# A change to a kernel

A Trainium2 kernel in Tile for eight cores. Each change is traced through the code before it is run; then its result is given, and at the end why.

## The inputs

From the reference program:

~~~python
kernel_name = 'mk_flamingo_gated_d1_seqx_r4_0bcec6'
~~~

The reference program's inputs, by name, type and shape, before any split over the cores:

~~~text
x: bfloat16 [2, 512, 1024]
ctx_4096: bfloat16 [2, 1024, 1024]
g_xattn: bfloat16 [1]
g_ffn: bfloat16 [1]
L0_xattn_x1_scale: bfloat16 [1]
L0_xattn_x1_zp: bfloat16 [1]
L0_xattn_x2_scale: bfloat16 [1]
L0_xattn_x2_zp: bfloat16 [1]
L0_ffn_W_base: bfloat16 [1024, 1024]
L0_ffn_b_base: bfloat16 [1024]
L0_ffn_W_gate: bfloat16 [8, 1024]
L0_ffn_W_thr: bfloat16 [1024]
L0_ffn_b_thr: bfloat16 [1]
L0_ffn_A_w: bfloat16 [8, 16, 1024]
L0_ffn_B_w: bfloat16 [8, 1024, 16]
~~~

## The kernel

This version passes the check below.

~~~python
from contextlib import ExitStack
import concourse.bass as bass
import concourse.tile as tile
from concourse import mybir
from concourse.masks import make_identity
from concourse.libnrt import (PhysicalAddress, logical_to_physical_core_id, get_dma_mask_from_physical)
F32 = mybir.dt.float32
BF = mybir.dt.bfloat16
U8 = mybir.dt.uint8
ALU = mybir.AluOpType
ACT = mybir.ActivationFunctionType
AX = mybir.AxisListType
ENG = mybir.EngineType
POOL = ENG.Pool
def input_shard_spec():
    return {
        "x": ("core_a", ("core_b", "hbm"), None),
        "ctx_4096": ("core_a", None, "hbm"),
        "L0_ffn_W_base": (("hbm", "core_b"), None),
        "L0_ffn_b_base": ("hbm",),
        "L0_ffn_B_w": (None, "hbm", None),
    }
def peers(arm):
    base = arm.logical - arm.logical % 8
    return arm.logical % 8, [PhysicalAddress.from_phys(logical_to_physical_core_id(base + r, arm.node_id_4))
                             for r in range(8)]
def kernel(tc, ins, outs):
    nc = tc.nc
    V, S, G, T = nc.vector, nc.scalar, nc.gpsimd, nc.tensor
    x, ctx = ins["x"], ins["ctx_4096"]
    W, b = ins["L0_ffn_W_base"], ins["L0_ffn_b_base"]
    Wg, Wt = ins["L0_ffn_W_gate"], ins["L0_ffn_W_thr"]
    A, B = ins["L0_ffn_A_w"], ins["L0_ffn_B_w"]
    out = outs[0]
    D = 1024
    with (
        tc.tile_pool(name="sb", bufs=1) as sb,
        tc.tile_pool(name="ps", bufs=2, space=bass.MemoryType.PSUM) as ps,
        tc.tile_pool(name="pa", bufs=1, space=bass.MemoryType.PSUM) as pa,
    ):
        manual = ExitStack()
        manual.enter_context(tc.manual_schedule(engines={ENG.PE, ENG.DVE, ENG.Activation, ENG.Pool, ENG.SP}))
        def sbt(shape, name, dt=BF):
            return sb.tile(shape, dt, name=name)
        xt = sbt([128, D], "xt")
        scal = sbt([128, 7], "scal")
        ctxt = sbt([128, 8, 512], "ctxt")
        def ld_scal(q, i):
            n = ["L0_xattn_x2_scale", "L0_xattn_x2_zp", "L0_xattn_x1_scale", "L0_xattn_x1_zp",
                 "g_xattn", "g_ffn", "L0_ffn_b_thr"][i]
            q.dma_start(out=scal[:, i:i + 1], in_=ins[n][:].unsqueeze(0).to_broadcast([128, 1]))
        def ld_ctx(k):
            nc.sync.dma_start(out=ctxt[:, 2 * k:2 * k + 2, :],
                              in_=ctx[0, k * 256:(k + 1) * 256, :].rearrange("(c p) d -> p c d", p=128))
        for h in range(2):
            nc.sync.dma_start(out=xt[:, h * 512:(h + 1) * 512], in_=x[0, :, h * 512:(h + 1) * 512])
        ld_ctx(0)
        ld_scal(nc.sync, 2)
        ld_scal(nc.sync, 3)
        for k in range(1, 4):
            ld_ctx(k)
        half = sbt([128, 1], "half", F32)
        V.memset(half[:], -0.5)
        dummy = sbt([128, 1], "dummy", F32)
        S.activation(out=dummy[:], in_=half[:], func=ACT.Tanh)
        apid = nc.scalar.partition_id()
        mine = [((apid // 2) % 2) * 256, 256 - ((apid // 2) % 2) * 256]
        At = sbt([128, D], "At")
        for h, off in enumerate([(apid % 2) * 512, 512 - (apid % 2) * 512]):
            nc.scalar.dma_start(out=At[:, h * 512:(h + 1) * 512],
                                in_=A[:, :, bass.ds(off, 512)].rearrange("e r d -> (e r) d"))
        pid = nc.sync.partition_id()
        quarters = [((pid // 2) % 2) * 256, 256 - ((pid // 2) % 2) * 256]
        offs = [(pid % 2) * 512, 512 - (pid % 2) * 512]
        Gt = sbt([9, D], "Gt")
        Wn = [sbt([128, 2, 512], f"Wn{h}") for h in range(2)]
        Bt = sbt([128, 8, 64], "Bt")
        row = sbt([128, 512], "row")
        def ld_w(h):
            nc.sync.dma_start(out=Wn[h][:], in_=W[:, bass.ds(offs[h], 512)].rearrange("(c p) d -> p c d", p=128))
        ld_w(0)
        for h in range(2):
            sl, src = slice(h * 512, (h + 1) * 512), bass.ds(offs[h], 512)
            nc.sync.dma_start(out=Gt[0:8, sl], in_=Wg[:, src])
            nc.sync.dma_start(out=Gt[8:9, sl], in_=Wt[src].unsqueeze(0))
        xo = [sbt([128, 512], f"xo{s}") for s in range(2)]
        q1T = [sbt([128, 8, 128], f"q1T{s}") for s in range(2)]
        x1 = [[sbt([128, 4, 128], f"x1_{s}{h}") for h in range(2)] for s in range(2)]
        ev = [[sbt([128, 8, 256], f"ev{s}{f}") for f in range(2)] for s in range(2)]
        WT = [[sbt([128, 4, 256], f"WT{f}{h}") for h in range(2)] for f in range(2)]
        shared = [*WT[1], row, xo[0], xo[1], q1T[1], x1[0][1], x1[1][1], *ev[0], *ev[1]]
        ones = sbt([128, 128], "ones")
        V.memset(ones[:], 1.0)
        zrow = sbt([128, 512], "zrow")
        V.memset(zrow[:], 0.0)
        floor = sbt([128, 9], "floor", F32)
        V.memset(floor[:], 0.0)
        V.memset(floor[:, 8:9], 1e-30)
        vv = [sbt([128, 18], f"vv{s}", F32) for s in range(2)]
        for v in vv:
            V.memset(v[:, 8:9], 0.0)
        AT = sbt([128, 8, 139], "AT")
        V.memset(AT[:, :, 137:138], 1.0 / D)
        V.memset(AT[:, :, 138:139], -1.0 / D)
        wsm = sbt([128, 130], "wsm")
        ms = [sbt([128, 128], f"ms{s}") for s in range(2)]
        msT = [sbt([128, 128], f"msT{s}") for s in range(2)]
        for t in (row, wsm, *ms, *msT):
            V.memset(t[:], 0.0)
        invD = sbt([128, 1], "invD")
        V.memset(invD[:], 1.0 / D)
        for i in (0, 1, 4):
            ld_scal(nc.gpsimd, i)
        ident = sbt([128, 128], "ident")
        make_identity(nc, ident[:])
        for i in (5, 6):
            ld_scal(nc.gpsimd, i)
        def bank(name):
            return pa.tile([128, 512], F32, name=name)
        def bank16(name, pool=pa):
            return pool.tile([128, 8, 128], BF, name=name)
        wb = bank("B1")
        def warm(n):
            for _ in range(n):
                T.matmul(wb[:], ones[:], zrow[:], start=True, stop=True)
        with tc.collective(replica_groups=[list(range(8))], shared_outs=[t[:] for t in shared], sems=17) as cc:
            sems = list(cc.sems)
            sx, sq, s10, s11, sw0, sw1, sws = sems[0:7]
            done, done_out = sems[7:9]
            arrivals = {(1, 0): [(sems[9], 0, 2, 16), (sems[10], 2, 4, 32), (sems[11], 4, 8, 32)], (1, 1): [(sems[12], 0, 8, 80)],
                        (0, 0): [(sems[13], 0, 2, 16), (sems[14], 2, 4, 32), (sems[15], 4, 8, 32)], (0, 1): [(sems[16], 0, 8, 80)]}
            def send(pp, me, dst, out_ap, in_ap, sem, local=None):
                cc.remote_dma(out_ap, in_ap, remote_sem=sem, pid=pp[dst].pnc, routing_id=pp[dst].rid,
                              local_sem=local or done,
                              dma_engine_mask=get_dma_mask_from_physical(pp[me].phys, pp[dst].phys))
            def swap(out_ap, in_ap, sem):
                for arm in tc.SwitchCoreId([POOL], n=512):
                    me, pp = peers(arm)
                    send(pp, me, me ^ 1, out_ap, in_ap, sem)
                cc.wait_inc(sem, 16, acquire=[out_ap])
            sc = sbt([128, 16], "sc", F32)
            u1 = sbt([128, D], "u1", U8)
            q1 = sbt([128, D], "q1")
            u2 = sbt([128, 8, 512], "u2", U8)
            q2 = sbt([128, 8, 512], "q2")
            st = sbt([128, 2, 6], "st", F32)
            mv = sbt([128, 8], "mv", F32)
            def p1(e, k, n=1):
                o, i = u2[:, k:k + n, :], ctxt[:, k:k + n, :]
                if e is S:
                    e.activation(out=o, in_=i, func=ACT.Identity, scale=sc[:, 7:8], bias=sc[:, 1:2])
                else:
                    e.tensor_scalar(out=o, in0=i, scalar1=sc[:, 7:8], scalar2=sc[:, 1:2], op0=ALU.mult, op1=ALU.add)
            def p2(e, k, n=1):
                o, i = q2[:, k:k + n, :], u2[:, k:k + n, :]
                if e is S:
                    e.activation(out=o, in_=i, func=ACT.Identity, bias=sc[:, 13:14])
                elif e is G:
                    e.tensor_scalar(out=o, in0=i, scalar1=1.0, scalar2=sc[:, 13:14], op0=ALU.mult, op1=ALU.add)
                else:
                    e.tensor_scalar(out=o, in0=i, scalar1=sc[:, 1:2], scalar2=None, op0=ALU.subtract)
            warm(15)
            for h in range(2):
                V.bn_stats(out=st[:, h, :], in_=xt[:, h * 512:(h + 1) * 512])
            V.bn_aggr(out=mv[:, 0:2], in_=st[:].rearrange("p a b -> p (a b)"))
            V.tensor_scalar_add(out=mv[:, 2:3], in0=mv[:, 1:2], scalar1=1e-5)
            G.tensor_tensor(out=mv[:, 3:4], in0=mv[:, 2:3], in1=half[:], op=ALU.pow)
            V.tensor_copy(out=sc[:, 0:2], in_=scal[:, 0:2])
            V.reciprocal(out=sc[:, 7:8], in_=sc[:, 0:1])
            V.tensor_copy(out=sc[:, 2:4], in_=scal[:, 2:4])
            V.tensor_scalar(out=sc[:, 13:14], in0=sc[:, 1:2], scalar1=-1.0, scalar2=None, op0=ALU.mult)
            V.reciprocal(out=sc[:, 4:5], in_=sc[:, 2:3])
            S.activation(out=sc[:, 9:10], in_=scal[:, 4:5], func=ACT.Tanh)
            p1(S, 0)
            p1(G, 1)
            p2(G, 1)
            V.tensor_tensor(out=mv[:, 4:5], in0=mv[:, 3:4], in1=sc[:, 4:5], op=ALU.mult)
            V.scalar_tensor_tensor(out=mv[:, 6:7], in0=mv[:, 0:1], scalar=mv[:, 4:5], in1=sc[:, 3:4],
                                   op0=ALU.mult, op1=ALU.subtract, reverse1=True)
            V.scalar_tensor_tensor(out=sc[:, 11:12], in0=sc[:, 2:3], scalar=sc[:, 0:1], in1=sc[:, 9:10],
                                   op0=ALU.mult, op1=ALU.mult)
            V.tensor_scalar(out=u1[:, 0:512], in0=xt[:, 0:512], scalar1=mv[:, 4:5], scalar2=mv[:, 6:7],
                            op0=ALU.mult, op1=ALU.add)
            S.activation(out=u1[:, 512:], in_=xt[:, 512:], func=ACT.Identity, scale=mv[:, 4:5], bias=mv[:, 6:7])
            p2(S, 0)
            for arm in tc.SwitchCoreId([POOL], n=512):
                me, pp = peers(arm)
                h = me % 2
                send(pp, me, me ^ 1, xo[1][:], xt[:, (1 - h) * 512:(2 - h) * 512], sx)
                send(pp, me, me, xo[0][:], xt[:, h * 512:(h + 1) * 512], sx)
            cc.wait_inc(sx, 32, acquire=[xo[0][:], xo[1][:]])
            p1(G, 2)
            p1(S, 4, 2)
            P = [[bank(f"{n}{i}") for i in range(2)] for n in "AB"]
            begun = {}
            def mm1(s, k, last=False):
                for m in range(4):
                    l = xo[s][:, m * 128:(m + 1) * 128] if k is None else q2[:, k, m * 128:(m + 1) * 128]
                    r = ident[:] if k is None else q1T[s][:, k, :]
                    T.matmul(P[s][m // 2][:, (m % 2) * 128:(m % 2 + 1) * 128], l, r, start=(s, m // 2) not in begun,
                             stop=last, skip_group_check=True)
                    begun[s, m // 2] = True
            def put_x1(s):
                own, sq_ = [t[:].rearrange("p a b -> p (a b)") for t in (x1[s][0], sqv[s][0])]
                V.tensor_copy(out=own[:, 0:256], in_=P[s][0][:, 0:256])
                S.activation(out=own[:, 256:], in_=P[s][1][:, 0:256], func=ACT.Copy)
                V.tensor_tensor(out=sq_[:, 0:256], in0=own[:, 0:256], in1=own[:, 0:256], op=ALU.mult)
                S.activation(out=sq_[:, 256:], in_=P[s][1][:, 0:256], func=ACT.Square)
            def tps(t, src, n):
                for j in range(8):
                    T.transpose(t[:, j, 0:n], src[:, j * 128:(j + 1) * 128], ident[0:n, 0:n])
            tq = []
            for h in range(2):
                sl = slice(h * 512, (h + 1) * 512)
                V.tensor_scalar(out=q1[:, sl], in0=u1[:, sl], scalar1=sc[:, 3:4], scalar2=sc[:, 11:12],
                                op0=ALU.subtract, op1=ALU.mult)
                t = bank16("tp", ps)
                tq.append(t)
                for j in range(4):
                    T.transpose(t[:, j, :], q1[:, (4 * h + j) * 128:(4 * h + j + 1) * 128], ident[:])
            tA = bank16("HG0")
            tps(tA, At, 128)
            for h in range(2):
                V.tensor_copy(out=q1T[0][:, 4 * h:4 * h + 4, :], in_=tq[h][:, 0:4, :])
            swap(q1T[1][:], q1T[0][:], sq)
            G.memset(Wn[1][0:1, 0, 0:1], 0.0)
            G.memset(Bt[0:1, 0, 0:1], 0.0)
            ld_w(1)
            for f in range(2):
                sl = bass.ds(quarters[f], 256)
                nc.sync.dma_start(out=Bt[64 * f:64 * f + 64], in_=B[:, sl, :].rearrange("e (p c) r -> p e (c r)", c=4))
                nc.sync.dma_start(out=row[1:2, f * 256:(f + 1) * 256], in_=b[sl].unsqueeze(0))
            p1(S, 6)
            p2(S, 6)
            p1(G, 3)
            p2(G, 3)
            p2(V, 2)
            p1(V, 7)
            p2(V, 4)
            p2(V, 5)
            p2(V, 7)
            S.activation(out=AT[:, :, 0:128], in_=tA[:], func=ACT.Copy)
            wsp = [sbt([128, 2], f"wsp{h}", F32) for h in range(2)]
            junk = sbt([128, 512], "junk")
            def share(out_ap, in_ap, sem):
                for arm in tc.SwitchCoreId([POOL], n=512):
                    me, pp = peers(arm)
                    send(pp, me, me ^ 2, out_ap, in_ap, sem)
                cc.wait_inc(sem, 16, acquire=[out_ap])
            def w_weights(h):
                w_transposes(h)
                share(WT[1][h][:], WT[0][h][:], [sw0, sw1][h])
            def w_transposes(h):
                t = ps.tile([128, 4, 2, 128], BF, name="tp")
                for kk in range(4):
                    for c in range(2):
                        T.transpose(t[:, kk, c, :], Wn[h][:, c, kk * 128:(kk + 1) * 128], ident[:])
                S.activation(out=WT[0][h][:].rearrange("p a b -> p (a b)"), in_=t[:].rearrange("p a b c -> p (a b c)"),
                             func=ACT.Copy)
            sqv = [[sbt([128, 4, 128], f"sqv{s}{h}") for h in range(2)] for s in range(2)]
            Bc = sbt([128, 4, 8, 16], "Bc")
            for k in (1, 0, 2, None):
                mm1(0, k)
            w_weights(0)
            for k in (4, 6, 5, 7):
                mm1(0, k)
            mm1(0, 3, last=True)
            tG = bank16("HG1")
            tps(tG, Gt, 9)
            put_x1(0)
            V.tensor_copy(out=AT[:, :, 128:136], in_=tG[:, :, 0:8])
            V.tensor_scalar(out=AT[:, :, 136:137], in0=tG[:, :, 8:9], scalar1=0.5, scalar2=None, op0=ALU.mult)
            swap(x1[1][1][:], x1[0][0][:], s11)
            ts1 = sbt([128, 4, 137], "ts1")
            ts2 = sbt([128, 2, 137], "ts2")
            G.tensor_tensor(out=ts1[:], in0=AT[:, 0:4, 0:137], in1=AT[:, 4:8, 0:137], op=ALU.add)
            G.tensor_tensor(out=ts2[:], in0=ts1[:, 0:2, :], in1=ts1[:, 2:4, :], op=ALU.add)
            for k in (None, 0, 1, 2, 3, 4, 5, 6):
                mm1(1, k)
            mm1(1, 7, last=True)
            S.activation(out=sc[:, 10:11], in_=scal[:, 5:6], func=ACT.Tanh)
            for c in range(2):
                S.activation(out=junk[:], in_=Wn[0][:, c, :], func=ACT.Copy, accum_out=wsp[0][:, c:c + 1])
            V.tensor_scalar(out=sc[:, 12:13], in0=scal[:, 6:7], scalar1=0.5, scalar2=None, op0=ALU.mult)
            V.reduce_sum(out=wsp[1][:], in_=Wn[1][:], axis=AX.X)
            V.tensor_add(out=wsm[:, 0:2], in0=wsp[0][:], in1=wsp[1][:])
            V.tensor_tensor(out=sqv[1][1][:], in0=x1[1][1][:], in1=x1[1][1][:], op=ALU.mult)
            put_x1(1)
            swap(x1[0][1][:], x1[1][0][:], s10)
            G.tensor_copy(out=Bc[:], in_=Bt[:].rearrange("p e (c r) -> p c e r", c=4))
            HG = [None, None]
            def hg(s, h, first):
                if first:
                    HG[s] = bank(f"HG{s}")
                for k in range(4 * h, 4 * h + 4):
                    T.matmul(HG[s][:, 0:139], x1[s][h][:, k % 4, :], AT[:, k, :], start=(first and k % 4 == 0),
                             stop=(not first and k % 4 == 3), skip_group_check=True)
            def sumsq(s):
                for k in range(8):
                    T.matmul(HG[s][:, 139:140], sqv[s][k // 4][:, k % 4, :], invD[:], start=False,
                             stop=(k == 7), skip_group_check=True)
            Y = {}
            def yw(s, f, lo=0, hi=8):
                if lo == 0:
                    Y[s, f] = bank({(1, 0): "A0", (1, 1): "B0", (0, 0): "B1", (0, 1): "A1"}[s, f])
                for k in range(lo, hi):
                    T.matmul(Y[s, f][:, 0:256], x1[s][k // 4][:, k % 4, :], WT[f][k // 4][:, k % 4, :],
                             start=(k == 0), stop=False, skip_group_check=True)
            R = [sbt([128, 512], f"R{s}") for s in range(2)]
            def resid(s):
                t = bank16(["HG1", "A1"][s])
                for m in range(4):
                    T.transpose(t[:, m, :], x1[s][0][:, m, :], ident[:])
                return t[:, 0:4, :].rearrange("p m d -> p (m d)")
            def put_resid(s, t):
                for q in range(2):
                    S.activation(out=R[s][:, bass.ds(mine[q], 256)], in_=t[:, q * 256:(q + 1) * 256], func=ACT.Copy)
            gv = [sbt([128, 16], f"gv{s}", F32) for s in range(2)]
            diag = [sbt([128, 128], f"diag{s}") for s in range(2)]
            hc = [sbt([128, 137], f"hc{s}", F32) for s in range(2)]
            hw = [sbt([128, 128], f"hw{s}") for s in range(2)]
            hwT = [sbt([128, 128], f"hwT{s}") for s in range(2)]
            def stats(s):
                g, H = gv[s], HG[s]
                yield V.tensor_scalar(out=g[:, 1:2], in0=H[:, 137:138], scalar1=H[:, 138:139], scalar2=H[:, 139:140],
                                      op0=ALU.mult, op1=ALU.add)
                yield V.tensor_scalar(out=g[:, 2:3], in0=g[:, 1:2], scalar1=0.0, scalar2=1e-5, op0=ALU.max, op1=ALU.add)
                G.tensor_tensor(out=g[:, 3:4], in0=g[:, 2:3], in1=half[:], op=ALU.pow)
                yield V.scalar_tensor_tensor(out=hc[s][:], in0=sA[:], scalar=H[:, 138:139], in1=H[:, 0:137],
                                             op0=ALU.mult, op1=ALU.add)
                yield V.reduce_max(out=g[:, 4:5], in_=hc[s][:, 128:136], axis=AX.X)
                yield V.tensor_scalar(out=hc[s][:, 128:136], in0=hc[s][:, 128:136], scalar1=g[:, 4:5], scalar2=None,
                                      op0=ALU.subtract)
                yield V.tensor_copy(out=ms[s][:, 0:1], in_=H[:, 138:139])
            def gate(s):
                g, v = gv[s], vv[s]
                S.activation(out=g[:, 7:8], in_=hc[s][:, 136:137], func=ACT.Tanh, scale=g[:, 3:4], bias=sc[:, 12:13])
                S.activation(out=v[:, 0:8], in_=hc[s][:, 128:136], func=ACT.Exp, scale=g[:, 3:4],
                             accum_out=g[:, 6:7])
                yield V.tensor_tensor(out=ms[s][:, 1:2], in0=g[:, 2:3], in1=g[:, 3:4], op=ALU.mult)
                yield V.tensor_scalar(out=g[:, 7:8], in0=g[:, 7:8], scalar1=0.0625, scalar2=0.0625,
                                      op0=ALU.mult, op1=ALU.add)
                yield V.tensor_tensor(out=g[:, 7:8], in0=g[:, 7:8], in1=g[:, 6:7], op=ALU.mult)
                yield V.scalar_tensor_tensor(out=v[:, 9:18], in0=v[:, 0:9], scalar=g[:, 7:8], in1=floor[:],
                                             op0=ALU.subtract, op1=ALU.max, accum_out=g[:, 8:9])
                yield V.reciprocal(out=g[:, 9:10], in_=g[:, 8:9])
                yield V.tensor_tensor(out=hw[s][:].rearrange("p (e r) -> p e r", e=8),
                                      in0=hc[s][:, 0:128].rearrange("p (e r) -> p e r", e=8),
                                      in1=v[:, 9:17].unsqueeze(2).to_broadcast([128, 8, 16]), op=ALU.mult)
                yield V.tensor_scalar(out=diag[s][:], in0=ident[:], scalar1=g[:, 9:10], scalar2=None, op0=ALU.mult)
                yield V.tensor_tensor(out=g[:, 12:13], in0=sc[:, 10:11], in1=g[:, 3:4], op=ALU.mult)
            def take(gen, n):
                for _ in range(n):
                    next(gen, None)
            def run(*gens):
                gens = list(gens)
                while gens:
                    for one in list(gens):
                        if next(one, None) is None:
                            gens.remove(one)
            def ms_rows(s):
                t = bank16("tp", ps)
                T.transpose(t[:, 0, :], ms[s][:], ident[:])
                S.activation(out=msT[s][0:2, :], in_=t[0:2, 0, :], func=ACT.Copy)
            def hw_rows(s):
                t = ps.tile([128, 512], F32, name="tp")
                T.matmul(t[:, 0:128], hw[s][:], diag[s][:], start=True, stop=True)
                V.tensor_copy(out=hwT[s][:], in_=t[:, 0:128])
            BT = sbt([128, 128, 4], "BT")
            BTf = BT[:].rearrange("p o c -> p (o c)")
            def means(s, f):
                sl = slice(f * 256, (f + 1) * 256)
                T.matmul(Y[s, f][:, 0:256], msT[s][:], row[:, sl], start=False, stop=False, skip_group_check=True)
            def low_rank(s, f):
                sl = slice(f * 256, (f + 1) * 256)
                T.matmul(Y[s, f][:, 0:256], hwT[s][:], BTf[:, sl], start=False, stop=True, skip_group_check=True)
            def finish(s, f):
                sl = slice(f * 256, (f + 1) * 256)
                e = ev[s][f]
                V.scalar_tensor_tensor(out=e[:, s, :], in0=Y[s, f][:, 0:256], scalar=gv[s][:, 12:13], in1=R[s][:, sl],
                                       op0=ALU.mult, op1=ALU.add)
                for arm in tc.SwitchCoreId([POOL], n=512):
                    me, pp = peers(arm)
                    if me == 0:
                        for sem, lo, hi, n in arrivals[s, f]:
                            cc.wait_inc(sem, n, acquire=[e[:, 1 ^ s, :] if hi == 2 else e[:, lo:hi, :]])
                    else:
                        (sem,) = [sem for sem, lo, hi, _ in arrivals[s, f] if lo <= me < hi]
                        send(pp, me, 0, e[:, me ^ s, :], e[:, s, :], sem, done_out)
                        if (s, f) == (0, 1):
                            n = get_dma_mask_from_physical(pp[me].phys, pp[0].phys).bit_count()
                            cc.wait_inc(done_out, 4 * n, acquire_for_writing=[ev[i][j][:, i, :] for i in (0, 1) for j in (0, 1)],
                                        block_collective=True)
            sA = sbt([128, 137], "sA", F32)
            w_transposes(1)
            hg(1, 0, True)
            hg(1, 1, False)
            sumsq(1)
            t = bank("A1")
            for k in range(2):
                T.matmul(t[:, 0:137], ones[:], ts2[:, k, :], start=(k == 0), stop=(k == 1))
            S.activation(out=sqv[0][1][:], in_=x1[0][1][:], func=ACT.Square)
            st1, st0, gt1, gt0 = stats(1), stats(0), gate(1), gate(0)
            share(WT[1][1][:], WT[0][1][:], sw1)
            take(st1, 2)
            V.tensor_copy(out=sA[:], in_=t[:, 0:137])
            run(st1)
            tB = bank16("tp", ps)
            for c in range(4):
                T.transpose(tB[:, c, :], Bc[:, c, :, :].rearrange("p e r -> p (e r)"), ident[:])
            tr = bank16("B1")
            for i in range(2):
                T.transpose(tr[:, i, :], wsm[:, i:i + 128], ident[:])
            S.activation(out=row[0:1, 0:256].rearrange("p (c n) -> p c n", c=2), in_=tr[0:1, 0:2, :], func=ACT.Copy)
            share(row[0:1, 256:512], row[0:1, 0:256], sws)
            hg(0, 0, True)
            hg(0, 1, False)
            sumsq(0)
            yw(1, 0, 0, 4)
            r1 = resid(1)
            take(gt1, 2)
            ms_rows(1)
            S.activation(out=BT[:].rearrange("p o c -> p c o"), in_=tB[:, 0:4, :], func=ACT.Copy, scale=2.0)
            yw(1, 0, 4, 8)
            put_resid(1, r1)
            take(st0, 2)
            take(gt1, 5)
            means(1, 0)
            take(st0, 1)
            hw_rows(1)
            take(st0, 3)
            take(gt1, 1)
            yw(1, 1, 0, 2)
            low_rank(1, 0)
            cc.wait_inc(done, 128, acquire_for_writing=[xt[:], q1T[0][:], x1[0][0][:], x1[1][0][:], WT[0][0][:], WT[0][1][:],
                                                        row[0:1, 0:256]], block_collective=True)
            finish(1, 0)
            yw(1, 1, 2, 8)
            means(1, 1)
            low_rank(1, 1)
            take(gt0, 4)
            finish(1, 1)
            run(gt0)
            yw(0, 0)
            ms_rows(0)
            hw_rows(0)
            r0 = resid(0)
            put_resid(0, r0)
            means(0, 0)
            yw(0, 1, 0, 2)
            low_rank(0, 0)
            finish(0, 0)
            yw(0, 1, 2, 8)
            means(0, 1)
            low_rank(0, 1)
            finish(0, 1)
        manual.close()
        oap = out[:, :, :]
        with tc.If(pid == 0):
            before = []
            for s, f in ((1, 0), (1, 1), (0, 0), (0, 1)):
                step = 131072 - 512 if s else 131072 + 512
                parts = [(oap.offset + s * 512 + (f ^ (lo // 2) % 2) * 256 + lo * 131072, step, 2, ev[s][f][:, lo:lo + 2, :])
                         for lo in (0, 2, 4, 6)]
                for off, stride, n, src in parts:
                    dst = bass.AP(oap.tensor, off, [[1024, 128], [stride, n], [1, 256]])
                    st_ = nc.sync.dma_start(out=dst, in_=src)
                    for other in before:
                        tc.declare_no_dep(st_.ins, other.ins, reason="the regions interleave but are disjoint")
                    before.append(st_)
~~~

## The check

Each version is built for the chip and then run in the instruction-level simulator with its race detector on. The run must end, and the outputs must be finite and agree with the reference within bounds. A version can fail by a data race, a semaphore race, a deadlock, NaN or inf, wrong values, a read of memory that it has not written, or a refusal by the build. The simulator fills memory that was never written with NaN and refuses most reads of bytes that still belong to an earlier tile. Tile gives a tile its slot at its first write; tiles of one tag take their slots in the order in which the code first writes them, while other ready work may be reordered; a deadlock over slots is found when the kernel is built. The race detector takes semaphore waits and drains, with what follows from them, as order. Queue order serves between TensorE's matmuls and transposes, except in the row-tile case below; on another engine it does not order a compute instruction's write after an earlier compute instruction's read, whatever the distance. It also counts as data races, when nothing orders them, two engines on one PSUM bank and 32-partition quadrant, reads included; two matmuls from different row tiles of one tiling mode into one bank and quadrant; and two Pool instructions in which different Q7 cores both read or both write the same 16 partitions, the cores being counted from each operand's start partition. A wait on an engine's compute instruction covers its earlier compute instructions. Most reads of SBUF or PSUM bytes last written under another tensor's name are refused, padding included.

## Change 1, to the kernel above

~~~diff
--- before.py
+++ after.py
@@ -123,12 +123,14 @@
         def warm(n):
             for _ in range(n):
                 T.matmul(wb[:], ones[:], zrow[:], start=True, stop=True)
-        with tc.collective(replica_groups=[list(range(8))], shared_outs=[t[:] for t in shared], sems=17) as cc:
+        with tc.collective(replica_groups=[list(range(8))], shared_outs=[t[:] for t in shared], sems=19) as cc:
             sems = list(cc.sems)
             sx, sq, s10, s11, sw0, sw1, sws = sems[0:7]
             done, done_out = sems[7:9]
-            arrivals = {(1, 0): [(sems[9], 0, 2, 16), (sems[10], 2, 4, 32), (sems[11], 4, 8, 32)], (1, 1): [(sems[12], 0, 8, 80)],
-                        (0, 0): [(sems[13], 0, 2, 16), (sems[14], 2, 4, 32), (sems[15], 4, 8, 32)], (0, 1): [(sems[16], 0, 8, 80)]}
+            cuts = {(1, 0): (0, 2, 4, 8), (1, 1): (0, 4, 8), (0, 0): (0, 2, 4, 8), (0, 1): (0, 4, 8)}
+            spare = iter(sems[9:19])
+            arrivals = {c: [(next(spare), lo, hi, 16 * (hi - lo - (lo == 0))) for lo, hi in zip(cut, cut[1:])]
+                        for c, cut in cuts.items()}
             def send(pp, me, dst, out_ap, in_ap, sem, local=None):
                 cc.remote_dma(out_ap, in_ap, remote_sem=sem, pid=pp[dst].pnc, routing_id=pp[dst].rid,
                               local_sem=local or done,
@@ -248,15 +250,21 @@
                     send(pp, me, me ^ 2, out_ap, in_ap, sem)
                 cc.wait_inc(sem, 16, acquire=[out_ap])
             def w_weights(h):
-                w_transposes(h)
+                t = ps.tile([128, 4, 2, 128], BF, name="tp")
+                w_transposes(h, t, 0, 4)
+                put_weights(h, t, 0, 4)
                 share(WT[1][h][:], WT[0][h][:], [sw0, sw1][h])
-            def w_transposes(h):
-                t = ps.tile([128, 4, 2, 128], BF, name="tp")
-                for kk in range(4):
+            def w_transposes(h, t, lo, hi):
+                for kk in range(lo, hi):
                     for c in range(2):
                         T.transpose(t[:, kk, c, :], Wn[h][:, c, kk * 128:(kk + 1) * 128], ident[:])
-                S.activation(out=WT[0][h][:].rearrange("p a b -> p (a b)"), in_=t[:].rearrange("p a b c -> p (a b c)"),
-                             func=ACT.Copy)
+            def put_weights(h, t, lo, hi, e=S):
+                o = WT[0][h][:, lo:hi, :].rearrange("p a b -> p (a b)")
+                i = t[:, lo:hi].rearrange("p a b c -> p (a b c)")
+                if e is S:
+                    S.activation(out=o, in_=i, func=ACT.Copy)
+                else:
+                    V.tensor_copy(out=o, in_=i)
             sqv = [[sbt([128, 4, 128], f"sqv{s}{h}") for h in range(2)] for s in range(2)]
             Bc = sbt([128, 4, 8, 16], "Bc")
             for k in (1, 0, 2, None):
@@ -314,7 +322,7 @@
                 return t[:, 0:4, :].rearrange("p m d -> p (m d)")
             def put_resid(s, t):
                 for q in range(2):
-                    S.activation(out=R[s][:, bass.ds(mine[q], 256)], in_=t[:, q * 256:(q + 1) * 256], func=ACT.Copy)
+                    S.activation(out=R[s][:, q * 256:(q + 1) * 256], in_=t[:, bass.ds(mine[q], 256)], func=ACT.Copy)
             gv = [sbt([128, 16], f"gv{s}", F32) for s in range(2)]
             diag = [sbt([128, 128], f"diag{s}") for s in range(2)]
             hc = [sbt([128, 137], f"hc{s}", F32) for s in range(2)]
@@ -326,12 +334,14 @@
                                       op0=ALU.mult, op1=ALU.add)
                 yield V.tensor_scalar(out=g[:, 2:3], in0=g[:, 1:2], scalar1=0.0, scalar2=1e-5, op0=ALU.max, op1=ALU.add)
                 G.tensor_tensor(out=g[:, 3:4], in0=g[:, 2:3], in1=half[:], op=ALU.pow)
-                yield V.scalar_tensor_tensor(out=hc[s][:], in0=sA[:], scalar=H[:, 138:139], in1=H[:, 0:137],
-                                             op0=ALU.mult, op1=ALU.add)
+                yield V.scalar_tensor_tensor(out=hc[s][:, 128:137], in0=sA[:, 128:137], scalar=H[:, 138:139],
+                                             in1=H[:, 128:137], op0=ALU.mult, op1=ALU.add)
                 yield V.reduce_max(out=g[:, 4:5], in_=hc[s][:, 128:136], axis=AX.X)
                 yield V.tensor_scalar(out=hc[s][:, 128:136], in0=hc[s][:, 128:136], scalar1=g[:, 4:5], scalar2=None,
                                       op0=ALU.subtract)
                 yield V.tensor_copy(out=ms[s][:, 0:1], in_=H[:, 138:139])
+                yield V.scalar_tensor_tensor(out=hc[s][:, 0:128], in0=sA[:, 0:128], scalar=H[:, 138:139],
+                                             in1=H[:, 0:128], op0=ALU.mult, op1=ALU.add)
             def gate(s):
                 g, v = gv[s], vv[s]
                 S.activation(out=g[:, 7:8], in_=hc[s][:, 136:137], func=ACT.Tanh, scale=g[:, 3:4], bias=sc[:, 12:13])
@@ -383,7 +393,8 @@
                     me, pp = peers(arm)
                     if me == 0:
                         for sem, lo, hi, n in arrivals[s, f]:
-                            cc.wait_inc(sem, n, acquire=[e[:, 1 ^ s, :] if hi == 2 else e[:, lo:hi, :]])
+                            there = ([e[:, 1 ^ s, :]] if lo == 0 else []) + ([e[:, max(lo, 2):hi, :]] if hi > 2 else [])
+                            cc.wait_inc(sem, n, acquire=there)
                     else:
                         (sem,) = [sem for sem, lo, hi, _ in arrivals[s, f] if lo <= me < hi]
                         send(pp, me, 0, e[:, me ^ s, :], e[:, s, :], sem, done_out)
@@ -392,18 +403,22 @@
                             cc.wait_inc(done_out, 4 * n, acquire_for_writing=[ev[i][j][:, i, :] for i in (0, 1) for j in (0, 1)],
                                         block_collective=True)
             sA = sbt([128, 137], "sA", F32)
-            w_transposes(1)
-            hg(1, 0, True)
-            hg(1, 1, False)
-            sumsq(1)
-            t = bank("A1")
+            tw = ps.tile([128, 4, 2, 128], BF, name="tp")
+            hg(1, 1, True)
+            w_transposes(1, tw, 0, 2)
+            t = bank("B1")
             for k in range(2):
                 T.matmul(t[:, 0:137], ones[:], ts2[:, k, :], start=(k == 0), stop=(k == 1))
-            S.activation(out=sqv[0][1][:], in_=x1[0][1][:], func=ACT.Square)
+            hg(1, 0, False)
+            sumsq(1)
+            w_transposes(1, tw, 2, 4)
+            put_weights(1, tw, 0, 2)
+            V.tensor_copy(out=sA[:], in_=t[:, 0:137])
+            put_weights(1, tw, 2, 4)
             st1, st0, gt1, gt0 = stats(1), stats(0), gate(1), gate(0)
             share(WT[1][1][:], WT[0][1][:], sw1)
-            take(st1, 2)
-            V.tensor_copy(out=sA[:], in_=t[:, 0:137])
+            take(st1, 3)
+            V.tensor_tensor(out=sqv[0][1][:], in0=x1[0][1][:], in1=x1[0][1][:], op=ALU.mult)
             run(st1)
             tB = bank16("tp", ps)
             for c in range(4):
~~~

### Trace

1. The hunks, in order.
 - Collective: `sems=19`; `cuts`, `spare` and a computed `arrivals` replace the literal table.
 - `w_weights`/`w_transposes`/`put_weights`: the tag "tp" tile is passed in and WT[0][h] may be written in pieces.
 - `put_resid`: the dynamic offset moves from the R write to the PSUM read.
 - `stats`: the `hc` instruction is split into columns 128:137 and 0:128, adding a yield at the end.
 - `finish`: acquire list built as `there`.
 - Tail: `tw`, `hg(1, 1, True)` before `hg(1, 0, False)`, `t` moves from bank A1 to B1, the sA copy moves earlier, the square of x1[0][1] goes from ScalarE to VectorE.

2. Semaphore count. `cuts` has 3 + 2 + 3 + 2 = 10 intervals, and `sems[9:19]` holds 10. The iterator is exactly used up, and no semaphore is shared with `done_out`, which is sems[8]. Closed.

3. Arrival counts. The formula is `16 * (hi - lo - (lo == 0))`. For (0,2) it gives 16, for (2,4) 32, for (4,8) 64, for (0,4) 48. The old table had 16, 32, 32 for the three intervals and 80 for (0,8). Do cores 4 to 7 give 16 each? The old numbers give 32/4 = 8 each, and 16 + 32 + 32 = 80 matches the single-interval rows. The printed line `n = get_dma_mask_from_physical(pp[me].phys, pp[0].phys).bit_count()` with `4 * n` for four sends says that one send counts by its mask's bits, which differ by the pair of cores. Sends inside the group of four count 16: eight sends give the `done` value 128. So the new wait of 64 in (4,8) meets only 32 increments, in all four (s, f). On core 0 the Pool queue stops at the last wait of `finish(1, 0)` and never passes it. This is a certain hang of core 0's Pool.

4. Acquire lists. For lo = 0, hi = 2: the slot `1 ^ s`. For (0,4): that slot and 2:4. For (4,8): 4:8. `max(lo, 2)` gives 2 and 4, and a sender's slot `me ^ s` stays within the same pair. Each core 1..7 falls in one interval, so `(sem,) =` unpacks. Closed.

5. Weights. `put_weights(1, tw, 0, 2)` moves [128, 2, 2, 128] into [128, 2, 256], 512 elements on each side, and the second call the rest. Does ScalarE read the bank while TensorE still writes its other half? Both calls come after `w_transposes(1, tw, 2, 4)` in the code, so the bank-level dependency puts the reads after all eight transposes. `share` sends WT[0][1] after both writes. Tag order is tq, tq, weights 0, tw, tB, unchanged. Closed.

6. Accumulation group. `hg(1, 1, True)` runs k = 4..7: start holds at k = 4, since 4 % 4 == 0. `hg(1, 0, False)` runs k = 0..3 with stop at 3. `sumsq(1)` writes column 139 with start False; the Trainium skill's PSUM page says that the first matmul cleared the bits of the whole bank, so its first write overwrites and the others add. x1[1][1] arrives through s11, and sqv[1] was written before. Closed.

7. Bank B1. Its tiles are wb, P[1][1], t, tr, Y[0, 0]. `t` waits for ScalarE's two reads of P[1][1] in `put_x1(1)`, which do not wait on any later TensorE work. The sA copy reads `t` before `tr` is first written. No cycle is visible. A1 now holds P[0][1], then resid(1), then Y[0, 1]. Closed.

8. `put_resid`. `mine` is [0, 256] or [256, 0], its own inverse, so R gets the same contents. The bf16 PSUM read starts at an even byte, within the first 512 elements that the four transposes wrote. ScalarE may read PSUM at element alignment. Closed.

9. `stats`. The yields number g1, g2, hc[128:137], max, subtract, ms copy, hc[0:128]: seven, where the old generator had six. Who drains each generator? For s = 1: `take(st1, 3)` then `run(st1)`, so all seven are issued, and hc[1] is whole before `hw[1]` in gate(1). sA is written before it is used.

10. For s = 0 the unchanged lines are `take(st0, 2)`, `take(st0, 1)`, `take(st0, 3)`. Their sum is 6. Trips: 1 to 2 issue g1 and g2; 3 issues the Pool pow and hc[0][:, 128:137]; 4 to 6 issue max, subtract and ms copy. Is there any later drain of st0? The tail has `take(gt1, 1)`, `take(gt0, 4)` and `run(gt0)` only, and the name st0 does not appear again. The seventh instruction, which writes hc[0][:, 0:128], is never issued.

11. Consumer: gate(0)'s sixth yield computes `hw[s]` from `in0=hc[s][:, 0:128]`. For s = 0 those 128 columns have no writer; hc0 is its own tile in a bufs=1 pool, so no earlier tile filled them either. They hold the simulator's NaN fill. The value goes into hw[0], through `hw_rows(0)` into hwT[0], and into Y[0, f] on every core.

12. Which is met first? The pow of stats(0) is queued on Pool at trip 3, before `finish(1, 0)`, so gate(0) does not depend on the stuck wait of step 3. VectorE on core 0 needs nothing from that Pool wait for `finish(1, 1)` or `run(gt0)`, and the other cores do not wait for core 0 there. The read in step 11 is thus executed on every core, while the hang shows only when nothing can advance.

13. The square of x1[0][1] on VectorE reads bytes acquired through s10 and is written before `sumsq(0)`. Closed.

14. Weighing: two faults are certain on every schedule, the unwritten hc[0][:, 0:128] and the wait of 64 for 32. The read is reached while the machine still moves, so the forecast is a read of memory never written, seen as NaN; the hang of core 0 stands behind it.

Verdict before the run: it reads memory that it has not written, or goes out of bounds (chance of passing: 2 in 100).

### Result

The version read memory that it had not written, or went out of bounds.

~~~text
concourse.bass_interp.WorkerFailure: Worker process crashed during simulation: 1 (exit code 1), 5 (exit code 1), 6 (exit code 1), 7 (exit code 1), 8 (exit code 1)
Worker 1 raised RuntimeError: Attempt to read data for sbuf tensor hc0_3491 (id: 69) accessed memory that's uninitialized
(The other workers' errors are in this exception's `raised`, and on stderr.)
~~~

## Trying a fix

Steps 10 and 11 name it: `hc0_3491` is `hc[0]`, whose columns 0:128 belong to the seventh yield, while the takes total 2 + 1 + 3. The last must be 4. Step 3's count of 64 needs mending too: cores 4 to 7 bring 8 each.

~~~diff
--- before.py
+++ after.py
@@ -130,5 +130,6 @@
             cuts = {(1, 0): (0, 2, 4, 8), (1, 1): (0, 4, 8), (0, 0): (0, 2, 4, 8), (0, 1): (0, 4, 8)}
             spare = iter(sems[9:19])
-            arrivals = {c: [(next(spare), lo, hi, 16 * (hi - lo - (lo == 0))) for lo, hi in zip(cut, cut[1:])]
+            arrivals = {c: [(next(spare), lo, hi, sum(16 if r < 4 else 8 for r in range(max(lo, 1), hi)))
+                             for lo, hi in zip(cut, cut[1:])]
                         for c, cut in cuts.items()}
             def send(pp, me, dst, out_ap, in_ap, sem, local=None):
@@ -444,5 +445,5 @@
             take(st0, 1)
             hw_rows(1)
-            take(st0, 3)
+            take(st0, 4)
             take(gt1, 1)
             yw(1, 1, 0, 2)
~~~

The takes now total seven, so hc[0][:, 0:128] is written on VectorE before `run(gt0)` reads it. The counts become 16, 32, 32 for three intervals and 48, 32 for two, each row totalling 80 as before. HG[0] keeps its bank until that last read, and no later tile takes the tag. The remaining risk is a fault behind the early stop, perhaps in the register-offset read of PSUM or the moved B1 tile; none is visible. Chance of passing: 88 in 100.

The patched version passed the check.

The pass confirms both edits together; neither was tested alone, and the patched version was not run on a chip. The patch cures the fault: the missing write is issued, and the announced counts match what arrives. It adds no order beyond the change's own and gives up no part of it. The counts still rest on the constants 16 and 8; `get_dma_mask_from_physical(...).bit_count()` for each sender would tie them to the masks.

## Why change 1 failed

The check refuses most reads of bytes never written, VectorE's read of `hc[0][:, 0:128]` here included, and a generator issues only the instructions that its resumptions reach. In the first kernel the same three takes were enough: `stats` had six yields, and the third wrote all 137 columns. A chip would be harmed too: by the code, whatever SBUF holds there goes through `hw[0]` and `hwT[0]` into `Y[0, f]`.

The count is a second fault by the code, though no run showed it alone: every announced count is waited for by the kernel's end, so it must not exceed what the senders add. The literal table in the first kernel kept that.

The trace in hindsight. The forecast was right. Step 10 decided it, and step 11 found the reader.

Step 3 is false where it says that on core 0 "the Pool queue stops at the last wait of `finish(1, 0)` and never passes it". Those `cc.wait_inc` calls lack `block_collective=True` and only declare a count, so only later users of the acquired `ev` slots and the kernel's end wait. Step 12's "stuck wait" repeats this. The count itself, 64 against 32, stands by the first kernel's constants, and the patched version passed with 32; the hang was not run alone.

Step 14's "seen as NaN" is false: the read was refused with a RuntimeError, so the value that step 11 follows did not reach `hw[0]` in the run.

To carry over. When a change adds a yield to a generator that is drained by fixed counts, add up the counts for each instance and check that the last yielded write is issued before its reader.
